# A change to a kernel

A Trainium2 kernel in raw Bass. Each change is traced through the code before it is run; then its result is given, and at the end why.

## The inputs

From the reference program:

~~~python
kernel_name = 'mk_early_fusion_d1_tok_img768_r4_4321bd'
~~~

The reference program's inputs, by name, type and shape:

~~~text
x: float32 [4, 3, 64, 64]
txt: float32 [4, 128, 192]
L0_tok_conv_w: float32 [192, 3, 4, 4]
L0_tok_conv_b: float32 [192]
L0_tok_k_w: float32 [96, 192]
L0_tok_k_b: float32 [96]
L0_tok_v_w: float32 [96, 192]
L0_tok_v_b: float32 [96]
L0_tok_q_w: float32 [96, 192]
L0_tok_q_b: float32 [96]
L0_tok_proj_w: float32 [192, 96]
L0_tok_proj_b: float32 [192]
L0_attn_Wqkv: float32 [192, 576]
L0_attn_bqkv: float32 [576]
L0_attn_Wb1: float32 [192, 128]
L0_attn_Wb2: float32 [128, 60]
L0_attn_temperature: float32 [1]
L0_attn_Wproj: float32 [192, 192]
L0_attn_bproj: float32 [192]
L0_attn_ln_w: float32 [192]
L0_attn_ln_b: float32 [192]
L0_attn_mn_w: float32 [16]
L0_attn_mn_b: float32 [16]
L0_ffn_router_w: float32 [8, 192]
L0_ffn_w1: float32 [8, 512, 192]
L0_ffn_w2: float32 [8, 192, 512]
~~~

## The kernel

This version passes the check below. Parts that the changes do not touch are left out, as marked.

~~~python
from contextlib import ExitStack
from math import log, prod
import concourse.bass as bass
from concourse import mybir
ALU = mybir.AluOpType
ACT = mybir.ActivationFunctionType
F32 = mybir.dt.float32
F16 = mybir.dt.float16
BF16 = mybir.dt.bfloat16
I32 = mybir.dt.int32
U32 = mybir.dt.uint32
AX_X = mybir.AxisListType.X
P = 128
B = 4
NI = 256
D = 192
DC = D // 2
KD = 96
NP1 = 3 * 4 * 4 + 1
CT = 3
T = B * CT
IT = NI // P
H = 12
DH = D // H
SLOT = 4 * DH
# ... lines 26 to 29 left out
FS = 4.0
HIDDEN = -1e30
VE = DH + 1
R = 128
# ... lines 34 to 54 left out
EPS = 1e-5
# ... lines 56 to 58 left out
def build(nc, A, x2_dram, y_dram, out):
    with ExitStack() as ctx:
        def sb(name, shape, dt=F32):
            return ctx.enter_context(nc.sbuf_tensor(name, shape, dt))
        def sem(name):
            return ctx.enter_context(nc.semaphore(name))
        bank = [ctx.enter_context(nc.psum_tensor(f"bank{i}", [P, 512], F32)) for i in range(8)]
        def parts_of(name, *shapes):
            sizes = [prod(s[1:]) for s in shapes]
            whole = places.setdefault(name, sb(name, [P, max_words[name]]) if name not in places else None)
            views, at_ = [], 0
            for shape, n in zip(shapes, sizes):
                view = whole[0:shape[0], at_:at_ + n]
                names = "abc"[:len(shape) - 1]
                if len(names) > 1:
                    view = view.rearrange("p (" + " ".join(names) + ") -> p " + " ".join(names), **dict(zip(names, shape[1:])))
                views.append(view)
                at_ += n
# ... lines 77 to 86 stand in the diff
        (x2,) = parts_of("second_place", (P, 2, CT * D))
        x2 = x2.rearrange("p b (c d) -> p b c d", d=D)
        xn, eb, th, g1, g1T, xs = parts_of("third_place", (P, 2, D), (P, 2, 2 * D), (P, 2, R), (P, 2, R), (P, 2, P), (P, 2 * D))
        xs = xs.bitcast(F16).rearrange("p (b n) -> p b n", b=2)
        osq, keep, ls, ex, pb, tmp, selsum, tot, inc, sel2 = parts_of(
            "third_place", (P, 2, H * DH), (P, E, T), (P, T, E), (P, T, E), (P, T, E), (P, T, E), (P, T, E), (P, E, T), (P, E, T), (P, 2 * T * E))
        osq = osq.rearrange("p v (h e) -> p v h e", e=DH)
        sel2 = sel2.rearrange("p (k t e) -> p k t e", k=2, e=E)
        wv, pjb = parts_of("fourth_place", (NP1, D), (1, D))
        (passed,) = parts_of("fourth_place", (1, NSP, E))
        ident = sb("ident", [P, P])
        ident16 = sb("ident16", [P, P], F16)
        ident_b = sb("ident_b", [P, P], BF16)
        hidden = sb("hidden", [P, P], BF16)
        before = sb("before", [P, P])
        ones = sb("ones", [P, P])
        headmask = sb("headmask", [P, G, HG, VE])
# ... lines 104 to 109 left out
        cwb = sb("cwb", [DC, 2, NP1])
# ... lines 111 to 114 left out
        wq = at_half[:].rearrange("p v i g l -> p (v i g l)").bitcast(F32)[:, 0:2 * (3 * D + R + E)].rearrange("p (c n) -> p c n", c=2)
# ... lines 116 to 125 left out
        w_half = sb("w_half", [P, 2, 2, 3 * D + R + E], F16)
        lnw = sb("lnw", [P, 2])
        lnb = sb("lnb", [P, 2])
        wb2 = sb("wb2", [R, 4 * H])
        wp = sb("wp", [DC + 1, 2, D + E])
        mnw = sb("mnw", [DC, 1])
        mnb = sb("mnb", [DC, 1])
        bp = sb("bp", [DC + 1, D])
# ... lines 134 to 137 left out
        nwt = sb("nwt", [P, 6, CT * H])
# ... lines 139 to 142 left out
        qk = sb("qk", [P, T, 2 * H, 4, DH], F16)
# ... lines 144 to 148 left out
        wpT = [v[:].rearrange("p t h -> p (t h)")[0:DC, 0:2 * (DC + 1)].rearrange("p (k n) -> p k n", k=2) for v in (ga, gb)]
        v32 = sb("v32", [P, T * H, DH])
        vg = sb("vg", [P, T * H, 2, VE], F16)
        state = sb("state", [P, G * HG * VE])
        st_half = sb("st_half", [P, 2, 2, G * HG * VE], F16)
        den_sq = sb("den_sq", [P, 2, CT * H])
        den_eps = sb("den_eps", [P, 1])
        vmean = sb("vmean", [P, 2, H])
        oT = sb("oT", [DC + 1, CT, 2, P])
        xr = sb("xr", [P, 2 * CT, 2 * D], F16)
        wr = sb("wr", [DC, 2, E])
# ... lines 160 to 223 left out
        s_step = sem("step")
# ... lines 225 to 262 left out
        s_sin_ready = sem("sin_ready")
        s_cos_ready = sem("cos_ready")
        s_gate_tanh = sem("gate_tanh")
        s_gated = sem("gated")
        s_vhigh_ready = sem("vhigh_ready")
        s_vg_ready = sem("vg_ready")
        s_t0_full = sem("t0_full")
        s_t0_free = sem("t0_free")
        s_t1_full = sem("t1_full")
        s_t1_free = sem("t1_free")
        s_at_mm = sem("at_mm")
        s_athigh_ready = sem("athigh_ready")
        s_atlow_ready = sem("atlow_ready")
        s_state_mm = sem("state_mm")
        s_state32 = sem("state32")
        s_sthigh_ready = sem("sthigh_ready")
        s_state_ready = sem("state_ready")
# ... lines 280 to 285 stand in the diff
        s_x2_ready = sem("x2_ready")
        s_last_oT_mm = sem("last_oT_mm")
        s_last_oT = sem("last_oT")
        s_last_proj = sem("last_proj")
        s_pair_proj = sem("pair_proj")
        s_r2_ready = sem("r2_ready")
        s_xhi_ready = sem("xhi_ready")
        s_xlo_ready = sem("xlo_ready")
        s_x2_stored = [sem(f"x2_stored{i}") for i in range(2)]
        s_w_loaded = [sem(f"w_loaded{i}") for i in range(2 * T // CT)]
        s_w_high = sem("w_high")
        s_w_low = sem("w_low")
        s_iota_ready = sem("iota_ready")
        s_ls_ready = sem("ls_ready")
        s_ex_ready = sem("ex_ready")
        s_pb_ready = sem("pb_ready")
        s_sel_ready = sem("sel_ready")
# ... lines 303 to 331 left out
        PT = T - CT
# ... lines 333 to 339 left out
        use0, use1 = turns(4, PT), turns(5, PT - 2)
# ... lines 341 to 354 left out
        def twice(t, n):
            return eb[:, t % 2, n * D:(n + 1) * D].rearrange("p (h e) -> p h e", e=DH).unsqueeze(2).broadcast_to([P, H, 2, DH])
# ... lines 357 to 361 left out
        num = bank[6][:, 0:H * VE].rearrange("p (h e) -> p h e", e=VE)
        yt = [v[:, 0:T * D].rearrange("p (t d) -> p t d", t=T) for v in (v32[:].rearrange("p t e -> p (t e)"), late)]
        block = ctx.enter_context(nc.Block())
        @block.sync
        def _(sp):
# ... lines 367 to 382 left out
            for dst, src_ in ((wq[:, :, 0:3 * D + R], A["wq"]), (lnw[:], A["lnw"]), (lnb[:], A["lnb"]), (bq, A["bqkv"]),
                             (wb2[:], A["wb2"]), (wp[0:DC, :, 0:D], A["wp"]), (mnw[:], A["mnw"]), (mnb[:], A["mnb"]),
                             (bp[DC:DC + 1, :], A["bproj"]), (temp[:], A["temp"]), (wr[:], A["wr"])):
# ... lines 386 to 413 left out
        def _(pool):
# ... lines 415 to 419 left out
            pool.memset(ident[:], 0.0).then_inc(s_pool_step, 1)
# ... lines 421 to 425 left out
            pool.memset(ln_fs[:], log(FS)).then_inc(s_pool_step, 1)
            step[0] = 7
            pool.wait_ge(s_pool_step, 7)
            for m in (ident, ident16, ident_b):
# ... lines 430 to 435 left out
            link(pool.affine_select(out=headmask[:], in_=headmask[:], compare_op=ALU.is_ge, fill=0.0, base=0,
                                    pattern=[[0, G], [-SLOT, HG], [0, VE]], channel_multiplier=1))
            pool.affine_select(out=headmask[:], in_=headmask[:], compare_op=ALU.is_ge, fill=0.0, base=SLOT - 1,
                               pattern=[[0, G], [SLOT, HG], [0, VE]], channel_multiplier=-1).then_inc(s_const_ready, 1)
# ... lines 440 to 455 left out
                pool.wait_ge(s_fhigh_ready, 2 * t + 2)
                if t == 0:
                    pool.wait_ge(s_w_low, FIRST)
                pool.tensor_tensor(half_of(t, 1, 1), twice(t, 1), half_of(t, 1, 0), ALU.subtract).then_inc(s_klow_ready, 1)
            def gated_values(b):
                w = slice(b * CT * H, (b + 1) * CT * H)
                g_ = gate1[:].rearrange("p t h -> p (t h)")[:, w]
                pool.tensor_tensor(v32[:, w, :], v32[:, w, :], g_.unsqueeze(2).broadcast_to([P, CT * H, DH]), ALU.mult).then_inc(s_gated, 1)
            def values_low(b):
                w = slice(b * CT * H, (b + 1) * CT * H)
                pool.wait_ge(s_vhigh_ready, b + 1)
                pool.tensor_tensor(vg[:, w, 1, 0:DH], v32[:, w, :], vg[:, w, 0, 0:DH], ALU.subtract).then_inc(s_vg_ready, 1)
            def rows_low(b):
                pool.wait_ge(s_xhi_ready, 2 * (b + 1))
                xrow, xf = xr[:, b % 2 * CT:(b % 2 + 1) * CT, :], x2[:, b % 2, :, :]
                pool.tensor_tensor(xrow[:, :, P:2 * P], xf[:, :, 0:P], xrow[:, :, 0:P], ALU.subtract).then_inc(s_xlo_ready, 1)
                pool.tensor_tensor(xrow[:, :, P + D:2 * D], xf[:, :, P:D], xrow[:, :, 2 * P:P + D], ALU.subtract).then_inc(s_xlo_ready, 1)
# ... lines 473 to 481 stand in the diff
            for t in range(1, T):
                if t < B:
                    pool.wait_ge(s_at_mm, 2 * t + 1)
                    gated_values(t)
# ... lines 486 to 491 stand in the diff
                    normed_heads(t // CT - 1)
                if t - 2 in rows_at:
                    pool.wait_ge(s_at_mm, 2 * t + 1)
                    rows_low(rows_at[t - 2])
            for b in range(1, B):
                rows_low(b)
            def gather(i):
                if i >= 4:
                    pool.wait_ge(s_xe_mm, i - 3)
                pool.indirect_dma_start(xg[:, i % 4, :], None, x2_dram, bass.IndirectOffsetOnAxis(ap=tok_row[:, i:i + 1], axis=0),
                                        bounds_check=NTOK - 1, oob_is_err=False).then_inc(s_gathered[i % 4], 16)
            def scatter(i):
                pool.wait_ge(s_y_ready, i + 1)
                pool.indirect_dma_start(y_dram, bass.IndirectOffsetOnAxis(ap=dst_row[:, i:i + 1], axis=0), ye[:, i % 4, :], None,
                                        bounds_check=2 * NTOK - 1, oob_is_err=False).then_inc(s_scattered[i % 4], 16)
            pool.wait_ge(s_rank_mm, 1)
            pool.wait_ge(s_xg_clear, 1)
# ... lines 509 to 519 left out
        def _(pe):
# ... lines 521 to 557 left out
            def prob_t(b):
# ... lines 559 to 564 left out
                for n in range(IT):
                    for j in range(IT):
                        mm = pe.transpose(bank[2 + b % 2][:, j * NI + n * P:j * NI + (n + 1) * P], prob[:, b % 2, n, j * P:(j + 1) * P], ident[:])
# ... lines 568 to 588 left out
            for j in range(2):
                pe.matmul(bank[7][:, D:D + E], ones[0:DC, :], wr[:, j, :], start=(j == 0), stop=(j == 1))
# ... lines 591 to 595 left out
            for c in range(2):
                mm = pe.matmul(bank[7][DC:DC + 1, 0:D], mnb[:, 0:1], wp[0:DC, c, 0:D], start=(c == 0), stop=(c == 1))
# ... lines 598 to 607 left out
            for j in range(2):
                rows = DC + j
                for k in range(2):
                    c0 = (2 * j + k) * (DC + 1)
                    mm = pe.transpose(bank[7][0:DC, c0:c0 + rows], wp[0:rows, j, k * DC:(k + 1) * DC], ident[0:rows, 0:rows])
# ... lines 613 to 615 left out
            for j in range(2):
                rows = DC + j
# ... lines 618 to 630 left out
            def projected(out_, t, c0, c1):
                x_, w = xT[:, t % 2], w_half[:, :, :, c0:c1]
# ... lines 633 to 648 left out
            def values_hidden(t):
# ... lines 650 to 652 left out
                projected(bank[4 + t % 2][:, 0:D + R + E], t, 2 * D, 3 * D + R + E).then_inc(s_vb_mm, 1)
            def hidden_t(t):
# ... lines 655 to 657 left out
                pe.transpose(bank[6][:, 0:P], g1[:, t % 2, :], ident[:]).then_inc(s_gT_mm, 1)
# ... lines 659 to 690 left out
            def masked_scores(t, half):
# ... lines 692 to 697 left out
                for i in range(HG):
                    pe.matmul(bank[2 + 2 * half + i][:, 0:GB * P].rearrange("p (g l) -> p g l", g=GB), ident_b[:], hidden[:].unsqueeze(1).broadcast_to([P, GB, P]),
# ... lines 700 to 709 left out
            def state_step(t):
                b, c = divmod(t, CT)
# ... lines 712 to 716 left out
                for g in range(G):
                    for v in range(2):
                        mm = pe.matmul(bank[7][:, g * HG * VE:(g + 1) * HG * VE],
# ... lines 720 to 723 left out
            def state_numerators(t):
                b, c = divmod(t, CT)
                if t == 0:
                    pe.wait_ge(s_gT_ready, T)
                else:
                    pe.wait_ge(s_o_ready, t)
                if c:
                    pe.wait_ge(s_state_ready, 2 * b + c)
                    for g in range(G):
                        w = slice(g * HG * VE, (g + 1) * HG * VE)
                        for v in range(2):
                            mm = pe.matmul(num[:, g * HG:(g + 1) * HG, :], qT[:, t % 2, g * P:(g + 1) * P], st_half[:, (t - 1) % 2, v, w],
                                           start=(g == 0 and v == 0), stop=False, skip_group_check=True)
                    mm.then_inc(s_stnum_mm, 1)
            def numerators(t, half):
                c = t % CT
                for n in (2 * half, 2 * half + 1):
                    i, g0 = n % 2, n // 2 * GB
                    pe.wait_ge(s_atlow_ready, 4 * t + n + 1)
                    for g in range(g0, g0 + GB):
                        hh = g * HG + i
                        for a_, v in ((0, 0), (0, 1), (1, 0)):
                            mm = pe.matmul(num[:, hh, :], at_half[:, a_, i, g, :], vg[:, t * H + hh, v, :],
                                           start=(c == 0 and n == 0 and g == 0 and a_ == 0 and v == 0), stop=(n == 3 and g == G - 1 and a_ == 1), skip_group_check=True)
                    mm.then_inc(s_num_mm, 1)
            def outputs_t(t):
                b, c = divmod(t, CT)
                pe.wait_ge(s_t0_free, use0["o", t])
# ... lines 752 to 758 stand in the diff
                pe.wait_ge(s_t1_free, use1["o", t])
                if t == 0:
                    pe.wait_ge(s_wpr_ready, 2)
                for j in range(2):
                    mm = pe.matmul(bank[1][:, 0:D + E], oT[0:DC + j, t % 2, j, :], wp[0:DC + j, j, :], start=(j == 0), stop=(j == 1))
                mm.then_inc(s_t1_full, 1)
            masked_scores(0, 0)
            masked_scores(0, 1)
            heads_t(1)
            state_step(0)
            state_numerators(0)
            for t in range(T + 1):
                if t < T:
                    numerators(t, 0)
                if t + 1 < T:
                    masked_scores(t + 1, 0)
                if t + 2 < T:
                    heads_t(t + 2)
                if t < T:
                    numerators(t, 1)
                if t + 1 < T:
                    masked_scores(t + 1, 1)
                if 0 <= t - 4 < PT:
                    outputs_t(t - 4)
                if 0 <= t - 5 < PT - 2:
                    project(t - 5)
                if t + 1 < T:
                    if (t + 1) % CT < 2:
                        state_step(t + 1)
                    state_numerators(t + 1)
            def last_outputs_t(i):
                mm = None
# ... lines 791 to 797 stand in the diff
                for j in range(2):
                    mm = pe.matmul(place, rows[0:DC + j, j, :], wp[0:DC + j, j, :], start=(j == 0), stop=(j == 1))
                return mm
            def column(bk, n):
                return bank[bk][:, n * (D + E):(n + 1) * (D + E)]
            pe.wait_ge(s_atlow_ready, 4 * T)
            pe.wait_ge(s_t0_free, use0["o", PT - 1] + 1)
            project_to(column(5, 0), oT[:, (PT - 2) % 2])
            project_to(column(5, 1), oT[:, (PT - 1) % 2]).then_inc(s_pair_proj, 1)
            pe.wait_ge(s_ohat_ready, B)
            last_outputs_t(0)
            last_outputs_t(1).then_inc(s_last_oT_mm, 1)
            pe.wait_ge(s_last_oT, 1)
            project_to(column(4, 0), oT[:, 0])
            project_to(column(4, 1), oT[:, 1]).then_inc(s_last_proj, 1)
            pe.wait_ge(s_ohat_ready, B + 1)
            last_outputs_t(2).then_inc(s_last_oT_mm, 1)
# ... lines 815 to 910 left out
        def _(act):
            def weights_high(n):
                w, high, _low = staged(n)
                act.wait_ge(s_w_loaded[n], 16 * (2 if jobs[n][0] == "w1b" else 1))
                act.activation(high, w, ACT.Copy, scale=WS).then_inc(s_w_high, 1)
            for dst, src_ in ((wq[0:DC, 0, 3 * D + R:], A["wr"][:, 0, :]), (wq[DC:P, 0, 3 * D + R:], A["wr"][0:P - DC, 1, :]),
                              (wq[0:D - P, 1, 3 * D + R:], A["wr"][P - DC:DC, 1, :]), (wq[D - P:P, 1, 3 * D + R:], A["wr"][P - DC:DC, 1, :])):
                act.dma_start(dst, src_).then_inc(s_wr_loaded, 16)
            act.wait_ge(s_setup_mm, 2)
            act.activation(wv, bank[2][0:NP1, 0:D], ACT.Copy).then_inc(s_wv_ready, 1)
            for i in range(2):
                act.wait_ge(s_g_mm, i + 1)
                act.activation(gsb[:, i * 512:(i + 1) * 512], bank[7][0:NP1, :], ACT.Copy).then_inc(s_g_ready, 1)
# ... lines 924 to 927 left out
            for i in range(B):
                act.wait_ge(s_vp_mm, i + 1)
                act.activation(vs[:, i * IT:(i + 1) * IT, :].rearrange("p a d -> p (a d)"), bank[5 + i % 2][:, 0:IT * D], ACT.Copy).then_inc(s_vp_ready, 1)
# ... lines 931 to 938 left out
            def himg(b):
                act.wait_ge(s_himg_mm, b + 1)
                act.wait_ge(s_rinv_ready, b + 1)
                for n in range(IT):
                    i = b * IT + n
                    act.activation(h[:, b * CT + n, :], bank[5 + b % 2][:, n * D:(n + 1) * D], ACT.Copy, scale=rinv[:, i:i + 1]).then_inc(s_himg_ready, 1)
# ... lines 945 to 947 left out
            for b in range(B):
# ... lines 949 to 951 left out
                if b == 1:
                    act.wait_ge(s_wq_ready, 5)
                    act.activation(w_half[:, 0, :, :], wq, ACT.Copy).then_inc(s_wqhigh_ready, 1)
                    act.wait_ge(s_bq_ready, 1)
                    act.activation(bias_half[:, 0, :], bq, ACT.Copy).then_inc(s_wqhigh_ready, 1)
            act.wait_ge(s_wpT_mm, 2)
            for j in range(2):
                act.activation(wpT[j][:, :, 0:DC + j], bank[7][0:DC, 2 * j * (DC + 1):2 * (j + 1) * (DC + 1)].rearrange("p (k n) -> p k n", k=2)[:, :, 0:DC + j],
                               ACT.Copy).then_inc(s_wpT_ready, 1)
            act.wait_ge(s_wpr_mm, 1)
            for j in range(2):
                act.activation(wp[0:DC + j, j, D:D + E], bank[7][0:DC + j, 400 + j * E:400 + (j + 1) * E], ACT.Copy).then_inc(s_wpr_ready, 1)
            def x_high(t):
# ... lines 965 to 967 left out
                act.activation(xs[:, t % 2, 0:P], xn[:, t % 2, 0:P], ACT.Copy).then_inc(s_xhigh_ready, 1)
                act.activation(xs[:, t % 2, 2 * P:P + D], xn[:, t % 2, P:D], ACT.Copy).then_inc(s_xhigh_ready, 1)
            x_high(0)
            x_high(1)
            for t in range(T + 2):
                if t < T:
# ... lines 974 to 977 left out
                    act.activation(eb[:, t % 2, :], bank[2 + t % 2][:, 0:2 * D], ACT.Exp, bias=ln_fs[:, 0:1], scale=1.0 / FS).then_inc(s_exp_ready, 1)
# ... lines 979 to 983 left out
                    act.activation(th[:, t % 2, :], bank[4 + t % 2][:, D:D + R], ACT.Tanh, scale=sh[:, t:t + 1]).then_inc(s_tanh_ready, 1)
                    act.activation(v32[:, t * H:(t + 1) * H, :], bank[4 + t % 2][:, 0:D].rearrange("p (h e) -> p h e", e=DH), ACT.Copy,
                                   scale=1.0 / VS).then_inc(s_v_ready, 1)
                if 1 <= t <= T:
# ... lines 988 to 990 left out
                    act.activation(g1T[:, (t - 1) % 2, :], bank[6][:, 0:P], ACT.Copy).then_inc(s_gT_ready, 1)
                if t >= 2:
                    act.wait_ge(s_pr_mm, t - 1)
                    act.activation(pr[:, t - 2, :], bank[7][:, 0:4 * H], ACT.Copy, scale=sh[:, t - 2:t - 1]).then_inc(s_pr_ready, 1)
                if t < T:
# ... lines 996 to 998 left out
                    for n in range(2):
                        act.activation(half_of(t, n, 0), twice(t, n), ACT.Copy).then_inc(s_fhigh_ready, 1)
            def heads_t(t):
# ... lines 1002 to 1006 left out
                act.activation(qT[:, t % 2, :], bank[0][:, 0:G * P // 2].bitcast(F16), ACT.Copy).then_inc(s_t0_free, 1)
                act.wait_ge(s_t1_full, use1["tr", t] + 1)
                act.activation(kT[:, t % 2, :], bank[1][:, 0:G * P // 2].bitcast(F16), ACT.Copy).then_inc(s_t1_free, 1)
# ... lines 1010 to 1025 left out
            def values_high(b):
                act.wait_ge(s_gated, b + 1)
                act.activation(vg[:, b * CT * H:(b + 1) * CT * H, 0, 0:DH], v32[:, b * CT * H:(b + 1) * CT * H, :], ACT.Copy).then_inc(s_vhigh_ready, 1)
            def rows_high(b):
                act.wait_ge(s_r2_ready, (1, 2, 2, 3)[b])
                if b >= 2:
                    act.wait_ge(s_xlo_ready, 2 * (b - 1))
                for t in range(b * CT, (b + 1) * CT):
                    act.activation(x2[:, b % 2, t % CT, :], h[:, t, :], ACT.Identity, bias=nwt[:, 4, t:t + 1], scale=r2[:, t:t + 1]).then_inc(s_x2_ready, 1)
                act.wait_ge(s_x2_ready, (b + 1) * CT)
                if b >= 2:
                    act.wait_ge(s_x2_stored[b % 2], 16)
                xrow, xf = xr[:, b % 2 * CT:(b % 2 + 1) * CT, :], x2[:, b % 2, :, :]
                act.activation(xrow[:, :, 0:P], xf[:, :, 0:P], ACT.Copy).then_inc(s_xhi_ready, 1)
                act.activation(xrow[:, :, 2 * P:P + D], xf[:, :, P:D], ACT.Copy).then_inc(s_xhi_ready, 1)
            def head_outputs(t):
                b, c = divmod(t, CT)
# ... lines 1043 to 1048 stand in the diff
            def state_high(t):
                act.wait_ge(s_state32, st_count(t) + 1)
                act.activation(st_half[:, t % 2, 0, :], state[:], ACT.Copy).then_inc(s_sthigh_ready, 1)
            values_high(0)
            heads_t(1)
            state_high(0)
            for t in range(T + 1):
                if t + 1 < T:
                    scores_high(t + 1, 0)
                    scores_high(t + 1, 1)
                if t + 2 < T:
                    heads_t(t + 2)
                if t < T:
                    head_outputs(t)
                if t + 1 < T:
                    scores_high(t + 1, 2)
                    scores_high(t + 1, 3)
                if 0 <= t - 4 < PT:
                    act.wait_ge(s_t0_full, use0["o", t - 4] + 1)
                    act.activation(oT[0:DC, (t - 4) % 2, :, :].rearrange("p c n -> p (c n)"), bank[0][0:DC, 0:2 * P], ACT.Copy).then_inc(s_t0_free, 1)
# ... lines 1069 to 1077 left out
            for i, w in ((0, 4 * P), (1, 2 * P)):
                act.wait_ge(s_last_oT_mm, i + 1)
                act.activation(oT[0:DC, 2 * i:2 * i + w // (2 * P), :, :].rearrange("p b c n -> p (b c n)"), bank[2 + i][0:DC, 0:w], ACT.Copy).then_inc(s_last_oT, 1)
# ... lines 1081 to 1085 left out
            act.activation(xg.rearrange("p k (a n) -> p (k a) n", n=P), ident16[:].unsqueeze(1).broadcast_to([P, 4 * 2 * D // P, P]), ACT.Copy, scale=0.0).then_inc(s_xg_clear, 1)
            act.wait_ge(s_cole_ready, 1)
            act.activation(colb[:, :, 0, :], cole, ACT.Copy, scale=row1[:, 0:1]).then_inc(s_colb_ready, 1)
# ... lines 1089 to 1095 left out
            def high_t(i, k, first=False):
# ... lines 1097 to 1099 left out
                act.activation(actT[:, k, 0, :], bank[6][:, 0:FI // 2].bitcast(F16), ACT.Copy).then_inc(s_actT_high, 1)
# ... lines 1101 to 1110 left out
            for b in range(B):
                act.wait_ge(s_y_loaded[0][b], 16)
                for t in range(b * CT, (b + 1) * CT):
                    act.activation(yt[0][:, t, :], yt[0][:, t, :], ACT.Copy, scale=gate[:, 0, t:t + 1]).then_inc(s_first_scaled, 1)
        @block.vector
        def _(dve):
            step = [0]
            def link(ins):
                step[0] += 1
                ins.then_inc(s_step, 1)
                dve.wait_ge(s_step, step[0])
            def after(ins):
                step[0] += 1
                ins.then_inc(s_step, 1)
                return step[0]
            def rsqrt_steps(y, a, w, ready=None, sq=None):
                sq = nwt[:, 5, 0:w] if sq is None else sq
                yi = y.bitcast(I32)
                n = after(dve.tensor_scalar(yi, a.bitcast(I32), 1, None, ALU.logical_shift_right))
                yield
                dve.wait_ge(s_step, n)
                n = after(dve.tensor_scalar(yi, yi, -1.0, RSQRT_MAGIC, ALU.mult, ALU.add))
                for i in range(3):
                    yield
                    dve.wait_ge(s_step, n)
                    n = after(dve.tensor_tensor(sq, y, y, ALU.mult))
                    yield
                    dve.wait_ge(s_step, n)
                    n = after(dve.scalar_tensor_tensor(out=sq, in0=sq, scalar=-0.5, in1=a, op0=ALU.mult, op1=ALU.mult))
                    yield
                    dve.wait_ge(s_step, n)
# ... lines 1142 to 1144 left out
                    n = after(dve.scalar_tensor_tensor(out=y, in0=sq, scalar=1.5, in1=y, op0=ALU.add, op1=ALU.mult))
                yield
                dve.wait_ge(s_step, n)
            dve.memset(ones[:], 1.0).then_inc(s_ones_ready, 1)
            dve.memset(w_half[D - P:D - P + 2, 1, 1, 3 * D:3 * D + R + E], 0.0).then_inc(s_ones_ready, 1)
            dve.memset(xT[D - P:D - P + 2, :, 3, :], 1.0).then_inc(s_ones_ready, 1)
            dve.memset(oT[DC:DC + 1, :, :, :], 1.0).then_inc(s_ones_ready, 1)
            link(dve.memset(vg[:, :, 0, DH:VE], 1.0))
            link(dve.memset(vg[:, :, 1, DH:VE], 0.0))
            link(dve.memset(den_eps[:], EPS ** 0.5 * 1e-6 * FS ** 2))
# ... lines 1155 to 1158 left out
            def weights_low(n, halves=(0, 1)):
                dve.wait_ge(s_w_high, n + 1)
                for half in halves:
                    w, high, low = staged(n, half)
                    ins = dve.scalar_tensor_tensor(out=low, in0=w, scalar=WS, in1=high, op0=ALU.mult, op1=ALU.subtract)
# ... lines 1164 to 1173 left out
            def centred(values, mean, ready):
                heads = values.rearrange("p (h e) -> p h e", e=DH)
                link(dve.tensor_reduce(mean, heads, AX_X, ALU.add))
                dve.scalar_tensor_tensor(out=heads, in0=mean.unsqueeze(2).broadcast_to([values.shape[0], H, DH]), scalar=-1.0 / DH,
                                         in1=heads, op0=ALU.mult, op1=ALU.add).then_inc(ready, 1)
            def biases():
# ... lines 1180 to 1182 left out
                dve.tensor_tensor(wp[DC:DC + 1, 1, 0:D], bank[7][DC:DC + 1, 0:D], bp[DC:DC + 1, :], ALU.add).then_inc(s_wp_ready, 1)
                n = after(dve.tensor_tensor(bq[:, 0:512], bank[4][0:1, 0:512], bq[:, 0:512], ALU.add))
                n = after(dve.tensor_tensor(bq[:, 512:3 * D], bank[7][0:1, 0:3 * D - 512], bq[:, 512:3 * D], ALU.add))
                dve.wait_ge(s_step, n)
                for w, scale in ((slice(0, 2 * D), FS), (slice(2 * D, 3 * D), VS)):
                    n = after(dve.tensor_scalar(bq[:, w], bq[:, w], scale, None, ALU.mult))
                n = after(dve.tensor_scalar(htemp[:], temp[:], 0.1, 2.0, ALU.max, ALU.min))
                dve.wait_ge(s_step, n)
                centred(bq[:, 2 * D:3 * D], vmean[0:1, 0, :], s_bq_ready)
                dve.wait_ge(s_wr_loaded, 16 * 4)
                sums = bank[7][:, D:D + E].unsqueeze(1).broadcast_to([P, 2, E])
                wrows = wq[:, :, 3 * D + R:]
                n = after(dve.scalar_tensor_tensor(out=wrows, in0=sums, scalar=-1.0 / D, in1=wrows, op0=ALU.mult, op1=ALU.add))
                dve.scalar_tensor_tensor(out=wr[:], in0=sums[0:DC], scalar=-1.0 / D, in1=wr[:], op0=ALU.mult, op1=ALU.add).then_inc(s_wr_ready, 1)
                dve.wait_ge(s_step, n)
                dve.tensor_scalar(wrows, wrows, RS, None, ALU.mult).then_inc(s_wq_ready, 1)
                n = after(dve.tensor_scalar(htemp[:], htemp[:], 0.5, None, ALU.mult))
            def weight_scales():
                for c in range(2):
                    n = after(dve.tensor_scalar(wq[:, c, 2 * D:3 * D], wq[:, c, 2 * D:3 * D], lnw[:, c:c + 1], VS, ALU.mult, ALU.mult))
                    dve.tensor_scalar(wq[:, c, 0:2 * D], wq[:, c, 0:2 * D], lnw[:, c:c + 1], FS, ALU.mult, ALU.mult).then_inc(s_wq_ready, 1)
                    dve.tensor_scalar(wp[0:DC, c, 0:D], wp[0:DC, c, 0:D], mnw[:, 0:1], None, ALU.mult).then_inc(s_wp_ready, 1)
                    dve.wait_ge(s_step, n)
# ... lines 1206 to 1209 left out
            def two_norms(t0, t1):
                n = t1 - t0
                a, r = nwt[:, 0, 0:2 * n], nwt[:, 1, 0:2 * n]
                link(dve.tensor_scalar(a[:, 0:n], mv[:, t0:t1, 1], EPS, None, ALU.add))
                link(dve.scalar_tensor_tensor(out=a[:, n:2 * n], in0=a[:, 0:n], scalar=EPS, in1=mv[:, t0:t1, 1], op0=ALU.mult, op1=ALU.add))
# ... lines 1215 to 1272 left out
            for t in range(T):
# ... lines 1274 to 1278 left out
                link(dve.tensor_scalar(eb[:, t % 2, :], eb[:, t % 2, :], FS, None, ALU.min))
# ... lines 1280 to 1283 left out
                dve.tensor_scalar(raw[:, t, :], bank[4 + t % 2][:, D + R:D + R + E], std[:, t:t + 1], 1.0 / RS, ALU.mult, ALU.mult)
                if t >= 2:
                    dve.wait_ge(s_gT_mm, t - 1)
                dve.scalar_tensor_tensor(out=g1[:, t % 2, :], in0=th[:, t % 2, :], scalar=1.0, in1=bank[4 + t % 2][:, D:D + R],
# ... lines 1288 to 1306 left out
            link(dve.tensor_tensor(gc[:], gc[:], gc[:], ALU.mult))
            link(dve.tensor_scalar(gc[:], gc[:], 2.0, -1.0, ALU.mult, ALU.add))
            dve.tensor_tensor(gc[:], gc[:], ga[:, :, 0:H], ALU.mult).then_inc(s_cos_ready, 1)
            scores_low(0, 0)
            dve.wait_ge(s_gate_tanh, 2)
            link(dve.tensor_scalar(gate1[:], gate1[:], 0.5, 1.5, ALU.mult, ALU.add))
            first = slice(0, CT * H)
            dve.tensor_tensor(v32[:, first, :], v32[:, first, :], gate1[:].rearrange("p t h -> p (t h)")[:, first].unsqueeze(2).broadcast_to([P, CT * H, DH]),
                              ALU.mult).then_inc(s_gated, 1)
            def second_norm(b0, b1):
                ts = slice(b0 * CT, b1 * CT)
                n_ = (b1 - b0) * CT
                va, r, nm = nwt[:, 2, 0:n_], r2[:, ts], nwt[:, 4, ts]
                n = after(dve.tensor_scalar(va, mv[:, ts, 1], EPS, None, ALU.add))
                yield
                dve.wait_ge(s_step, n)
                yield from rsqrt_steps(r, va, n_, sq=nwt[:, 2, T:T + n_])
# ... lines 1324 to 1336 stand in the diff
                if b < B - 1:
                    if b:
                        dve.wait_ge(s_ohat_ready, b)
                    for _ in rsqrt_steps(r, va, CT * H, s_rstd_ready):
                        yield
                    return
# ... lines 1343 to 1349 stand in the diff
                dve.tensor_tensor(hr[:, tt, :], bank[1][:, 0:D + E], hr[:, tt, :], ALU.add).then_inc(s_t1_free, 1)
                yield
                dve.wait_ge(s_t1_free, u + 1)
                n = after(dve.bn_stats(stat[:, tt, :], h[:, tt, :]))
                yield
                dve.wait_ge(s_step, n)
                n = after(dve.bn_aggr(mv[:, tt, :], stat[:, tt, :]))
                yield
                dve.wait_ge(s_step, n)
            def go_on(chain):
                next(chain, None)
            def finish(chain):
                for _ in chain:
                    pass
            def state_product(t):
                n = st_count(t)
                dve.wait_ge(s_state_mm, n + 1)
                if n:
                    dve.wait_ge(s_state_ready, n)
                dve.tensor_tensor(state[:], bank[7][:, 0:H * VE],
# ... lines 1370 to 1373 left out
            dve.tensor_tensor(vg[:, first, 1, 0:DH], v32[:, first, :], vg[:, first, 0, 0:DH], ALU.subtract).then_inc(s_vg_ready, 1)
# ... lines 1375 to 1378 left out
            def pair_sum():
                ts = slice(PT - 2, PT)
                dve.wait_ge(s_pair_proj, 1)
                n = after(dve.tensor_tensor(hr[:, ts, :], bank[5][:, 0:2 * (D + E)].rearrange("p (t d) -> p t d", t=2), hr[:, ts, :], ALU.add))
                yield
                dve.wait_ge(s_step, n)
                for t in range(PT - 2, PT):
                    n = after(dve.bn_stats(stat[:, t, :], h[:, t, :]))
                    yield
                dve.wait_ge(s_step, n)
                for t in range(PT - 2, PT):
                    n = after(dve.bn_aggr(mv[:, t, :], stat[:, t, :]))
                yield
                dve.wait_ge(s_step, n)
            chain = iter(())
            for t in range(T):
                if t and t % CT == 0:
                    chain = head_norm(t // CT - 1)
                if t in rows_at:
                    chain = second_norm(rows_at[t], rows_at[t] + 1)
                go_on(chain)
                if t + 1 < T:
                    for n in range(2):
                        scores_low(t + 1, n)
                        go_on(chain)
# ... lines 1404 to 1410 stand in the diff
                    if (t + 1) % CT < 2:
                        state_product(t + 1)
                        go_on(chain)
# ... lines 1414 to 1419 stand in the diff
                    finish(chain)
                if t == 1:
                    dve.memset(keep, 1.0)
                    dve.wait_ge(s_iota_ready, 5)
                    for k in range(WIN // 2):
                        n_const = after(dve.memset(pow8[:].rearrange("p (a k) -> p a k", a=2)[:, :, k], float(8 ** k)))
                    dve.wait_ge(s_step, n_const)
                    link(dve.memset(keep[:, :, 0:1], 0.0))
            def bt(v, n=E):
                return v.unsqueeze(2).broadcast_to([P, T, n])
            def be(v):
                return v.unsqueeze(1).broadcast_to([P, T, E])
            def pair_rows():
                yield from pair_sum()
                yield from second_norm(1, B - 1)
            head_var(T - 1)
            rows = pair_rows()
            together(head_norm(B - 1, CT - 1, CT), rows)
            width = D + E
            dve.wait_ge(s_last_proj, 1)
            n_last = after(dve.tensor_tensor(hr[:, PT:T - 1, :], bank[4][:, 0:2 * width].rearrange("p (t d) -> p t d", t=2), hr[:, PT:T - 1, :], ALU.add))
            go_on(rows)
            dve.wait_ge(s_step, n_last)
            for t in range(PT, T - 1):
# ... lines 1444 to 1449 left out
            def first_of(eq, dst):
                n = after(dve.tensor_tensor(eq, eq, be(iota_e[:]), ALU.mult))
                yield
                dve.wait_ge(s_step, n)
                n = after(dve.tensor_reduce(mx, eq, AX_X, ALU.min))
                yield
                dve.wait_ge(s_step, n)
                n = after(dve.tensor_tensor(dst, be(iota_e[:]), bt(mx), ALU.is_equal))
                yield
                dve.wait_ge(s_step, n)
            def selection():
                n = after(dve.tensor_reduce(mx, raw, AX_X, ALU.max))
                yield
                dve.wait_ge(s_step, n)
                n = after(dve.tensor_tensor(ls, raw, bt(mx), ALU.subtract))
                yield
                dve.wait_ge(s_step, n)
                n = after(dve.tensor_scalar(tmp, ls, 0.0, None, ALU.is_equal))
                yield
                dve.wait_ge(s_step, n)
                yield from first_of(tmp, sel[:, 0, :, :])
                n = after(dve.scalar_tensor_tensor(out=pb, in0=sel[:, 0, :, :], scalar=-1e30, in1=ls, op0=ALU.mult, op1=ALU.add))
                yield
                dve.wait_ge(s_step, n)
                n = after(dve.tensor_reduce(mx, pb, AX_X, ALU.max))
                yield
                dve.wait_ge(s_step, n)
                n = after(dve.tensor_tensor(tmp, pb, bt(mx), ALU.is_equal))
                yield
                dve.wait_ge(s_step, n)
                yield from first_of(tmp, sel[:, 1, :, :])
                dve.tensor_tensor(selsum, sel[:, 0, :, :], sel[:, 1, :, :], ALU.add).then_inc(s_sel_ready, 1)
            def last_rows():
                n = after(dve.bn_stats(stat[:, T - 1, :], h[:, T - 1, :]))
                yield
                dve.wait_ge(s_step, n)
                for t in range(PT, T):
                    n = after(dve.bn_aggr(mv[:, t, :], stat[:, t, :]))
                yield
                dve.wait_ge(s_step, n)
                yield from second_norm(B - 1, B)
# ... lines 1491 to 1498 left out
            n_tiles = after(dve.tensor_scalar(cnti[:], inc[:, :, T - 1], float(P - 1), None, ALU.add))
            n_before = after(dve.tensor_tensor(tot, inc, tot, ALU.subtract))
            dve.wait_ge(s_step, n_tiles)
            n_tiles = after(dve.tensor_scalar(cnti[:], cnti[:], 7, None, ALU.logical_shift_right))
            dve.wait_ge(s_step, n_before)
            n_before = after(dve.tensor_tensor(tmp, bank[0][:, 0:T * E].rearrange("p (t e) -> p t e", e=E), tot.rearrange("p e t -> p t e"), ALU.add))
            dve.wait_ge(s_step, n_tiles)
# ... lines 1506 to 1510 left out
            link(dve.tensor_tensor(sel2, sel[:], tmp.unsqueeze(1).broadcast_to(both), ALU.mult))
# ... lines 1512 to 1517 left out
            dve.tensor_tensor(cole, iota_p[:, 0:NSP].unsqueeze(1).broadcast_to([P, 2 * T, NSP]),
                              slotf[:, 0, :].unsqueeze(2).broadcast_to([P, 2 * T, NSP]), ALU.is_equal).then_inc(s_cole_ready, 1)
            for n in range(2 * T // E):
                dve.tensor_tensor(cola[:, n * E:(n + 1) * E, :], iota_p16[:].unsqueeze(1).broadcast_to([P, E, P]),
                                  slotf[:, 1, n * E:(n + 1) * E].unsqueeze(2).broadcast_to([P, E, P]), ALU.is_equal).then_inc(s_onehot_ready, 1)
                if n == 0:
                    dve.wait_ge(s_cole_ready, 1)
                    dve.tensor_tensor(colb[:, :, 1, :], cole, choice1[:].unsqueeze(2).broadcast_to([P, 2 * T, NSP]), ALU.mult).then_inc(s_colb_ready, 1)
            link(dve.tensor_tensor(passed, cnt[0:1, 1, :].unsqueeze(1).broadcast_to([1, NSP, E]),
                                   iota_p[0:1, 0:NSP].unsqueeze(2).broadcast_to([1, NSP, E]), ALU.is_le))
# ... lines 1528 to 1538 left out
            for n, i in enumerate(WINDOWS):
                ins = dve.tensor_tensor(packf[:, n, :], expf[:, i:i + WIN], pow8[:], ALU.mult)
# ... lines 1541 to 1615 left out
def kernel(**inputs):
# ... lines 1617 to 1621 left out
    two = lambda w: np.ascontiguousarray(w.reshape(2, DC, -1).transpose(1, 0, 2))
# ... lines 1623 to 1626 left out
    wb2 = a["L0_attn_Wb2"].reshape(R, H, 5)
    lay = {
# ... lines 1629 to 1642 left out
        "mnw": np.tile(a["L0_attn_mn_w"], DC // DH)[:, None],
        "mnb": np.tile(a["L0_attn_mn_b"], DC // DH)[:, None],
        "bproj": a["L0_attn_bproj"][None],
        "temp": np.broadcast_to(a["L0_attn_temperature"][None], (P, 1)),
# ... lines 1647 to 1660 left out
~~~

## The check

Each version is built for the chip and then run in the instruction-level simulator with its race detector on. The run must end, and the outputs must be finite and agree with the reference within bounds. A version can fail by a data race, a semaphore race, a deadlock, NaN or inf, wrong values, a read of memory that it has not written, or a refusal by the build. The simulator fills memory that was never written with NaN and refuses most reads of bytes that still belong to an earlier tile. The race detector takes semaphore waits and drains, with what follows from them, as order. Queue order serves between TensorE's matmuls and transposes, except in the row-tile case below; on another engine it does not order a compute instruction's write after an earlier compute instruction's read, whatever the distance. It also counts as data races, when nothing orders them, two engines on one PSUM bank and 32-partition quadrant, reads included; two matmuls from different row tiles of one tiling mode into one bank and quadrant; and two Pool instructions in which different Q7 cores both read or both write the same 16 partitions, the cores being counted from each operand's start partition. A wait on an engine's compute instruction covers its earlier compute instructions. Most reads of SBUF or PSUM bytes last written under another tensor's name are refused, padding included.

## Change 1, to the kernel above

~~~diff
--- before.py
+++ after.py
@@ -77,10 +77,11 @@
             assert at_ <= max_words[name]
             return views
         places = {}
-        max_words = {"first_place": 2 * CT * D, "second_place": 2 * CT * D, "fourth_place": 2 * D, "third_place": 2 * (D + 2 * D + 3 * R + D)}
+        max_words = {"first_place": 2 * CT * H * VE, "second_place": 2 * CT * D, "fourth_place": 2 * D, "third_place": 2 * (D + 2 * D + 3 * R + D)}
         wtok, btok, pjt = parts_of("first_place", (DC, 2, 3 * KD), (1, 3 * KD), (KD, D))
-        (o,) = parts_of("first_place", (P, 2, CT * H * DH))
-        o = o.rearrange("p b (h e) -> p b h e", e=DH)
+        (o_den,) = parts_of("first_place", (P, 2, CT * H * VE))
+        o_den = o_den.rearrange("p b (h e) -> p b h e", e=VE)
+        o = o_den[:, :, :, 0:DH]
         (bias_half,) = parts_of("first_place", (1, 3 * D))
         bias_half = bias_half.bitcast(F16).rearrange("p (v n) -> p v n", v=2)
         bq, pr = parts_of("second_place", (1, 3 * D), (P, T, 4 * H))
@@ -280,6 +281,7 @@
         s_stnum_mm = sem("stnum_mm")
         s_num_mm = sem("num_mm")
         s_o_ready = sem("o_ready")
+        s_osq_ready = sem("osq_ready")
         s_var_ready = sem("var_ready")
         s_ohat_ready = sem("ohat_ready")
         s_rstd_ready = sem("rstd_ready")
@@ -473,9 +475,16 @@
             def state_low(t):
                 pool.wait_ge(s_sthigh_ready, st_count(t) + 1)
                 pool.tensor_tensor(st_half[:, t % 2, 1, :], state[:], st_half[:, t % 2, 0, :], ALU.subtract).then_inc(s_state_ready, 1)
+            def squares(t):
+                b, c = divmod(t, CT)
+                pool.wait_ge(s_o_ready, t + 1)
+                if t >= 2:
+                    pool.wait_ge(s_var_ready, t - 1)
+                ot = o[:, b % 2, c * H:(c + 1) * H, :]
+                pool.tensor_tensor(osq[:, t % 2], ot, ot, ALU.mult).then_inc(s_osq_ready, 1)
             def normed_heads(b):
                 pool.wait_ge(s_rstd_ready, b + 1)
-                pool.tensor_tensor(o[:, b % 2], o[:, b % 2], nwt[:, 1, :].unsqueeze(2).broadcast_to([P, CT * H, DH]), ALU.mult).then_inc(s_ohat_ready, 1)
+                pool.tensor_tensor(v32[:, b * CT * H:(b + 1) * CT * H, :], o[:, b % 2], nwt[:, 1, :].unsqueeze(2).broadcast_to([P, CT * H, DH]), ALU.mult).then_inc(s_ohat_ready, 1)
             pool.wait_ge(s_gated, 1)
             pool.wait_ge(s_vg_ready, 1)
             state_low(0)
@@ -486,6 +495,8 @@
                 if t % CT == 2 and t // CT + 1 < B:
                     pool.wait_ge(s_at_mm, 2 * t + 1)
                     values_low(t // CT + 1)
+                if t <= PT:
+                    squares(t - 1)
                 if t % CT < 2:
                     state_low(t)
                 if t % CT == 0:
@@ -752,7 +763,7 @@
                 pe.wait_ge(s_ohat_ready, b + 1)
                 for j in range(2):
                     mm = pe.transpose(bank[0][0:DC, j * P:(j + 1) * P],
-                                      o[:, b % 2, c * H:(c + 1) * H, :].rearrange("p h e -> p (h e)")[:, j * DC:(j + 1) * DC], ident[:])
+                                      v32[:, t * H:(t + 1) * H, :].rearrange("p h e -> p (h e)")[:, j * DC:(j + 1) * DC], ident[:])
                 mm.then_inc(s_t0_full, 1)
             def project(t):
                 pe.wait_ge(s_t0_free, use0["o", t] + 1)
@@ -791,7 +802,7 @@
                 for j in range(2):
                     c0 = i % 2 * 2 * P + j * P
                     mm = pe.transpose(bank[2 + i // 2][0:DC, c0:c0 + P],
-                                      o[:, (B - 1) % 2, i * H:(i + 1) * H, :].rearrange("p h e -> p (h e)")[:, j * DC:(j + 1) * DC], ident[:])
+                                      v32[:, (PT + i) * H:(PT + i + 1) * H, :].rearrange("p h e -> p (h e)")[:, j * DC:(j + 1) * DC], ident[:])
                 return mm
             def project_to(place, rows):
                 mm = None
@@ -1043,6 +1054,9 @@
                 act.wait_ge(s_num_mm, 4 * (t + 1))
                 if t >= 2:
                     act.wait_ge(s_var_ready, t - 1)
+                if b < B - 1:
+                    act.activation(o_den[:, b % 2, c * H:(c + 1) * H, :], num, ACT.Copy).then_inc(s_o_ready, 1)
+                    return
                 act.activation(osq[:, t % 2], num[:, :, 0:DH], ACT.Square)
                 act.activation(o[:, b % 2, c * H:(c + 1) * H, :], num[:, :, 0:DH], ACT.Copy)
                 act.activation(den_sq[:, b % 2, c * H:(c + 1) * H], num[:, :, DH], ACT.Square, bias=den_eps[:, 0:1], scale=EPS ** 0.5).then_inc(s_o_ready, 1)
@@ -1324,13 +1338,25 @@
                 dve.scalar_tensor_tensor(out=nm, in0=mv[:, ts, 0], scalar=-1.0, in1=r, op0=ALU.mult, op1=ALU.mult).then_inc(s_r2_ready, 1)
             def head_var(t):
                 b, c = divmod(t, CT)
-                dve.wait_ge(s_o_ready, t + 1)
+                if b < B - 1:
+                    dve.wait_ge(s_osq_ready, t + 1)
+                else:
+                    dve.wait_ge(s_o_ready, t + 1)
                 dve.tensor_reduce(nwt[:, 3 * (b % 2), c * H:(c + 1) * H], osq[:, t % 2], AX_X, ALU.add).then_inc(s_var_ready, 1)
             def head_norm(b, c0=0, c1=CT):
                 w = slice(c0 * H, c1 * H)
                 ob = o[:, b % 2, w, :]
                 va, r = nwt[:, 3 * (b % 2), w], nwt[:, 1, w]
                 dve.wait_ge(s_var_ready, b * CT + c1)
+                if b < B - 1:
+                    dve.wait_ge(s_o_ready, (b + 1) * CT)
+                    den = den_sq[:, b % 2, :]
+                    n = after(dve.tensor_scalar(den, o_den[:, b % 2, :, DH], EPS ** 0.5, EPS ** 0.5 * 1e-6 * FS ** 2, ALU.mult, ALU.add))
+                    yield
+                    dve.wait_ge(s_step, n)
+                    n = after(dve.tensor_tensor(den, den, den, ALU.mult))
+                    yield
+                    dve.wait_ge(s_step, n)
                 n = after(dve.scalar_tensor_tensor(out=va, in0=va, scalar=1.0 / DH, in1=den_sq[:, b % 2, w], op0=ALU.mult, op1=ALU.add))
                 yield
                 dve.wait_ge(s_step, n)
@@ -1343,7 +1369,7 @@
                 if c0 == 0:
                     dve.wait_ge(s_ohat_ready, b)
                 yield from rsqrt_steps(r, va, (c1 - c0) * H)
-                dve.tensor_tensor(ob, ob, r.unsqueeze(2).broadcast_to([P, (c1 - c0) * H, DH]), ALU.mult).then_inc(s_ohat_ready, 1)
+                dve.tensor_tensor(v32[:, (b * CT + c0) * H:(b * CT + c1) * H, :], ob, r.unsqueeze(2).broadcast_to([P, (c1 - c0) * H, DH]), ALU.mult).then_inc(s_ohat_ready, 1)
             def tile_sum(tt):
                 u = use1["o", tt]
                 dve.wait_ge(s_t1_full, u + 1)
@@ -1404,7 +1430,8 @@
                 if t in low_at:
                     weights_low(low_at[t])
                 if t + 1 < T:
-                    head_var(t)
+                    if t >= PT:
+                        head_var(t)
                     if t == T - 2:
                         chain = head_norm(B - 1, 0, CT - 1)
                     go_on(chain)
@@ -1414,6 +1441,8 @@
                     for n in range(2, 4):
                         scores_low(t + 1, n)
                         go_on(chain)
+                    if t < PT:
+                        head_var(t)
                 if t >= 5:
                     together(tile_sum(t - 5), chain)
                 if t != T - 2:
~~~

### Trace

1. Hunks in order.
   - `max_words["first_place"]` goes from 1152 to 2·3·12·17 = 1224 words. `o` becomes the `0:DH` part of `o_den`.
   - There is a new semaphore `s_osq_ready`.
   - Pool gains `squares(t)`, which reads `o`, writes `osq` and waits on `s_o_ready` and `s_var_ready`. `normed_heads` now writes `v32`.
   - The Pool loop calls `squares(t - 1)` for t <= PT.
   - PE `outputs_t` and `last_outputs_t` transpose from `v32`.
   - ACT `head_outputs` for b < 3 makes one copy of bank 6 into `o_den`.
   - DVE `head_var` waits on `s_osq_ready` for b < 3. `head_norm` computes `den_sq` itself with two more yields. Its last multiply writes `v32`.
   - In the DVE loop, `head_var(t)` for t < PT moves behind `scores_low(t + 1, 3)`.

2. Space and shapes. `first_place` grows by 288 bytes per partition. `wtok, btok, pjt` take 576 + 288 + 192 = 1056 words, which fits in 1224. `num` is [P, 12, 17] and the `o_den` slice is [P, 12, 17], so the shapes match. Pool's operands in `squares` are all SBUF, so the ban on Pool touching PSUM does not bite.

3. Values of the denominator. ACT computed `(EPS**0.5·den + den_eps)²`, with `den_eps` set to `EPS ** 0.5 * 1e-6 * FS ** 2`. DVE now computes the same sum with `ALU.mult, ALU.add` and then `tensor_tensor(den, den, den, ALU.mult)`, with a `s_step` wait between. The results are equal up to rounding.

4. Is `o_den[:, 0]` overwritten by b = 2 too early? At t = 6 ACT waits `s_var_ready` >= 5, which is `head_var(4)`. That waits `s_osq_ready` >= 5, from `squares(4)` in Pool's t = 5 trip, behind `normed_heads(0)` of trip 3. A wait on a Pool compute instruction covers its earlier compute instructions. DVE's own read of the denominators lies in trip 3. This is ordered by `act.wait_ge(s_var_ready, t - 1)`.

5. Is `v32` still being read when `normed_heads(b)` writes it? For b = 1, `values_low(1)` is in Pool trip 2 and `squares(5)` in trip 6. `head_var(5)` waits on the latter, and `s_rstd_ready` 2 follows on DVE. ACT's `values_high` precedes the ACT copies that `s_o_ready` counts. So the write comes after those reads. Whether a left-out line gives `v32` another use in that time cannot be seen.

6. Do the new waits form a cycle? The first trips:
   - DVE trip 0 ends with `head_var(0)`, waiting `s_osq_ready` >= 1. Pool trip 1 issues `squares(0)` after `gated_values(1)`, whose wait `s_at_mm` >= 3 is met by `masked_scores(1, 0)` in PE trip 0. Then `state_low(1)` follows. No earlier Pool wait needs DVE beyond `head_var(0)`.
   - DVE trip 1 ends with `head_var(1)`, served by Pool trip 2.
   - DVE trip 2 ends with `head_var(2)`, served by `squares(2)` in Pool trip 3, which stands ahead of `state_low(3)` and `normed_heads(0)` there. This passes too.

7. Trip 3 on Pool. The order is `gated_values(3)` (3 < B), `squares(2)`, `state_low(3)`, then, since 3 % CT == 0, `normed_heads(0)`. Its first line is `pool.wait_ge(s_rstd_ready, b + 1)`, that is >= 1. `squares(3)` stands only in trip 4, behind this wait. Pool issues its queue in order, so `s_osq_ready` cannot reach 4 until `s_rstd_ready` reaches 1.

8. Trip 3 on DVE. `chain = head_norm(0)`, and at the end of the trip `if t < PT: head_var(t)` waits `s_osq_ready` >= 4. The question is whether the chain has issued its `s_rstd_ready` increment by then. `finish(chain)` comes only after `head_var(3)`, so only the `go_on` calls ahead of it count:
   - one before the scores;
   - two after `scores_low(4, 0)` and `scores_low(4, 1)`;
   - one after the `t >= PT` block;
   - one after `state_product(4)`, since 4 % 3 = 1 < 2;
   - two after `scores_low(4, 2)` and `scores_low(4, 3)`.

   That is seven resumptions.

9. Yields of `head_norm(0)` ahead of the increment. There is one after the `den` scale, one after the `den` square and one after the `va` step, making three. `rsqrt_steps(r, va, CT * H, s_rstd_ready)` adds one after the shift, then three per iteration (at the top, after the square, after the -0.5 step). With three iterations that is 1 + 9 = 10. Thirteen yields lie ahead of the last Newton product, so it needs a fourteenth resumption.

10. The lines that attach `ready` (1142 to 1144) are left out, but the count is robust. They stand after the third yield of an iteration, so even an increment in the first iteration has 3 + 1 + 3 = 7 yields before it and needs the eighth resumption. Seven are made. The seventh stops inside the first iteration, after the -0.5 product. No printed line increments `s_rstd_ready` elsewhere.

11. The cycle therefore closes. DVE stands at `dve.wait_ge(s_osq_ready, t + 1)` with t = 3. Pool stands at `s_rstd_ready` >= 1 in trip 3. The remaining Newton steps are behind DVE's wait, and `squares(3)` is behind Pool's. ACT cannot break it, because it increments neither semaphore. Before the change `head_var(3)` waited on `s_o_ready` alone, which does not pass through Pool's `normed_heads(0)`.

12. Could an earlier fault be reported first? `osq` occupies the words of `xn`. `squares(0)` waits on `s_o_ready` >= 1, which is far behind the projections. `squares(t)` waits `s_var_ready` >= t - 1 before reusing its slot. Bank 6 is released by the single ACT copy that carries `s_o_ready`. No unordered pair shows in trips 0 to 3.

13. Weighing. The cycle at DVE trip 3 depends only on the program order of two in-order queues, so it holds on every schedule. Nothing else found comes before it. The forecast is a deadlock between DVE and Pool at tile 3.

Verdict before the run: it deadlocks (chance of passing: 3 in 100).

### Result

The version deadlocked.

~~~text
DeadlockException: Deadlock detected!
simulate(): machine quiescent with 26 timeline(s) still parked — deadlock:
  core 0 I-1502: parked on SemWait { wait: SyncWait { sync_type: semaphore, id: 183, ant_name: Some("ohat_ready"), wait_mode: sem_ge_imm, wait_value: Some(1), wait_reg: None }, receive_overhead_ns: 29 }
  core 0 I-243: parked on SemWait { wait: SyncWait { sync_type: semaphore, id: 184, ant_name: Some("rstd_ready"), wait_mode: sem_ge_imm, wait_value: Some(1), wait_reg: None }, receive_overhead_ns: 35 }
  core 0 I-4544: parked on SemWait { wait: SyncWait { sync_type: semaphore, id: 167, ant_name: Some("t0_full"), wait_mode: sem_ge_imm, wait_value: Some(8), wait_reg: None }, receive_overhead_ns: 8 }
  core 0 I-5375: parked on SemWait { wait: SyncWait { sync_type: semaphore, id: 181, ant_name: Some("osq_ready"), wait_mode: sem_ge_imm, wait_value: Some(4), wait_reg: None }, receive_overhead_ns: 7 }
[cut]
~~~

## Trying a fix

Steps 7 to 11 found this. `osq_ready` at 4 is `head_var(3)`; `rstd_ready` at 1 is `normed_heads(0)`; `ohat_ready` and `t0_full` waits are downstream; the message is cut. The repair finishes the chain before `head_var(t)`, which keeps Pool's order unchanged.

~~~diff
--- before.py
+++ after.py
@@ -1443,4 +1443,5 @@
                         go_on(chain)
                     if t < PT:
+                        finish(chain)
                         head_var(t)
                 if t >= 5:
~~~

With `finish(chain)` first, `s_rstd_ready` rises in trips 3 and 6 before DVE waits for `squares(t)`, so Pool passes `normed_heads` and reaches it. The chain waits only on earlier tiles and earlier `s_ohat_ready` counts. `together` then receives an exhausted chain, as it already does in trip 7. The left-out uses of `v32` and the waits in left-out lines remain a risk, since tiles beyond 3 have not yet run to their end. Chance of passing: 82 in 100.

The patched version passed the check.

The pass confirms that the cycle is gone; the patched version was not run on a chip. The patch cures the fault. In trip 6 it gives up interleaving the chain's remaining steps with `tile_sum(1)`. Issuing `normed_heads` on Pool behind the next trip's `squares` is another place to mend, untried. That trip 7 already hands `together` an exhausted chain, and that the `t0_full` wait is downstream, rest on left-out lines.

## Why change 1 failed

The rule comes from the code: an in-order queue cannot reach an increment that stands behind its own blocked wait. Before the change, the wait of `head_var(3)` was met by ACT, so no Pool instruction queued behind `normed_heads(0)` was needed. The Trainium skill's PSUM page calls the VectorE and GpSimdE queues strict FIFO, so a chip would hang too; not run.

The trace in hindsight. The forecast was right, and steps 7 to 11 decided it: the seven resumptions and the thirteen yields recount from the code.

Step 6 rested on a guess, since the increments of `s_at_mm` are left out; the failing run settles it for the first trips, because DVE got as far as `head_var(3)`. Step 6 also passes over the `s_iota_ready` wait that stands behind `head_var(1)` in DVE's trip 1; the run got past that too. Step 5's order for ACT's `values_high` rests on left-out calls for later images. Step 10 handled its left-out lines by a bound: even the first product needs an eighth resumption. The patched version keeps the `v32` and `o_den` writes and passes, which bears out step 4 and settles the doubt of step 5 under the checker.

To carry over. When a reduction's input moves to another engine, find which wait on that engine precedes the new producer, and count whether the generator chain on the consumer's queue has issued the matching increment before the consumer's new wait.
